# A change to a kernel

A Trainium2 kernel in raw Bass. Each change is traced through the code before it is run; then its result is given, and at the end why.

## The inputs

The reference program's inputs, by name, type and shape:

~~~text
x: float32 [4, 512, 256]
ctx_1024: float32 [4, 512, 256]
g_xattn: float32 [2]
g_ffn: float32 [2]
L0_xattn_W_q: float32 [256, 256]
L0_xattn_W_k: float32 [256, 256]
L0_xattn_W_v: float32 [256, 256]
L0_xattn_W_o: float32 [256, 256]
L0_ffn_scores: float32 [1024, 8]
L0_ffn_expert_weights: float32 [1024, 2]
L0_ffn_expert_indices: int32 [1024, 2]
L0_ffn_w1: float32 [8, 256, 1024]
L0_ffn_w2: float32 [8, 1024, 256]
L0_ffn_bias: float32 [256]
L1_xattn_Wq: float32 [256, 256]
L1_xattn_bq: float32 [256]
L1_xattn_Wk: float32 [256, 256]
L1_xattn_bk: float32 [256]
L1_xattn_Wv: float32 [256, 256]
L1_xattn_bv: float32 [256]
L1_xattn_Wo: float32 [256, 256]
L1_xattn_bo: float32 [256]
L1_ffn_w_gate: float32 [768, 256]
L1_ffn_w_up: float32 [768, 256]
L1_ffn_w_down: float32 [256, 768]
~~~

## The kernel

This version passes the check below. Parts that the changes do not touch are left out, as marked.

~~~python
from contextlib import ExitStack
import numpy as np
# ... lines 3 to 8 stand in the diff
U16 = mybir.dt.uint16
U32 = mybir.dt.uint32
ALU = mybir.AluOpType
ACT = mybir.ActivationFunctionType
AX = mybir.AxisListType
P = 128
D = 256
KC = D // P
B, S = 4, 512
NT = B * S // P
TB = S // P
H, DK = 16, 16
G = 4
NG = H // G
# ... lines 23 to 28 left out
QF = 768
QC = QF // P
# ... lines 31 to 33 left out
ROWS = 6 * DK
RUNS = [(0, 3), (3, 2), (5, 1)]
MAGIC = 1.5 * 2.0 ** 23
ROOT_BITS = float(0x5f3759df)
QMAX = 32767.0
TINY = 1e-12
# ... lines 40 to 48 stand in the diff
        def sb(name, shape, dt=F32):
            return ctx.enter_context(nc.sbuf_tensor(name, shape, dt))
# ... lines 51 to 64 stand in the diff
        ones = sb("ones", [P, P])
        gates = sb("gates", [P, 4])
        tg = sb("tg", [P, 4])
        bias_row = sb("bias_row", [P, D])
# ... lines 69 to 77 left out
        MX = sb("MX", [P, 2, TB, G])
        MP = sb("MP", [P, TB, PARTS, G], BF16)
        MD = sb("MD", [P, TB, G])
        MR = sb("MR", [PARTS * G, 2, S], BF16)
        rden = sb("rden", [P, TB, G])
# ... lines 83 to 92 left out
        before = sb("before", [P, ROUTED, E])
# ... lines 94 to 102 left out
        cm = sb("cm", [P, 2])
        cmx = sb("cmx", [P, 64])
        table = sb("table", [P, 1])
        gcol = sb("gcol", [P, 2])
        gcol_int = sb("gcol_int", [P, 2], I16)
        gcol_steps = sb("gcol_steps", [P, 2], U16)
        ws = sb("ws", [P, 3, 3, QC * D // BLOCK])
# ... lines 110 to 112 left out
        ones_tile = sb("ones_tile", [P, PARTS * H * S // P], BF16)
        W1 = BIG[:, 0:E * KC * FF]
        W2 = BIG[:, E * KC * FF:2 * E * KC * FF]
        QS = BIG[:, 28672:32768].bitcast(BF16).rearrange("p (g h t) -> p g h t", g=NG, h=G)
        KS = KSt[:, :].rearrange("p (g h t) -> p g h t", g=NG, h=G)
        OALL = BIG[:, 24576:28672].rearrange("p (i n) -> p i n", i=NT)
        at = 0
        CT = BIG[:, at:at + 4096].rearrange("p (c t) -> p c t", c=KC); at += 4096
        XNT = BIG[:, at:at + 1024].rearrange("p (c t) -> p c t", c=KC); at += 1024
        PT = BIG[:, at:at + 3072].bitcast(BF16).rearrange("p (j r t) -> p j r t", j=4, r=PARTS); at += 3072
        VBS = BIG[:, at:at + B * TB * H * (DK + 1)].rearrange("p (b t h d) -> p b t h d", b=B, t=TB, h=H); at += B * TB * H * (DK + 1)
        VB_ONES = VBS.rearrange("p b t h d -> p (b t h) d")[:, :, DK:DK + 1]
        RB = BIG[:, at:at + 1024].rearrange("p (j t) -> p j t", j=2); at += 1024
        AW = BIG[:, at:at + 1536].rearrange("p (c n) -> p c n", c=3 * KC); at += 1536
        assert at <= E * KC * FF
        assert E * KC * FF <= 24576 - 3 * QC * D
# ... lines 129 to 135 stand in the diff
        ones_dram = nc.dram_tensor("ones_rows_kept", (PARTS, NG, G, S), BF16).ap()
        xs_dram = nc.dram_tensor("slot_rows", ((SLOT_TILES + 1) * P, D), F32).ap()
        ys_dram = nc.dram_tensor("slot_results", ((SLOT_TILES + 1) * P, D), F32).ap()
        x_in = [sem(f"x_in{b}") for b in range(B)]
# ... lines 140 to 155 left out
        dve_link = sem("dve_link")
# ... lines 157 to 224 left out
        qwt_ready = sem("qwt_ready")
        col_max = sem("col_max")
        max_spread = sem("max_spread")
        nx_ready = sem("nx_ready")
        nx_turned = sem("nx_turned")
        nxt_ready = sem("nxt_ready")
# ... lines 231 to 236 stand in the diff
        qw_step = sem("qw_step")
        up_int = sem("up_int")
        sig_round = sem("sig_round")
        gate_scaled = sem("gate_scaled")
        o_scaled = sem("o_scaled")
        sig_done = sem("sig_done")
        prod_done = sem("prod_done")
# ... lines 244 to 247 left out
        def moe_buffers():
            return dict(
# ... lines 250 to 252 left out
                w1=Pt[:, :].rearrange("p (q c n) -> p q c n", q=2, c=KC),
                ht=[OT[:, :, :].rearrange("p q t -> p (q t)").rearrange("p (c n) -> p c n", c=FC),
                    VS[:, :, :, :, :].rearrange("p g t h d -> p (g t h d)")[:, 0:FF].rearrange("p (c n) -> p c n", c=FC)],
                got=BIG[:, 24576:28672].rearrange("p (k i n) -> p k i n", k=TOPK, i=ROUTED),
            )
# ... lines 258 to 270 stand in the diff
            w = Q["raw"][:, k * QC * D:(k + 1) * QC * D]
            return w, w.rearrange("p (b n) -> p b n", n=BLOCK), QC * D // BLOCK
        M = moe_buffers()
        Q = quant_buffers()
        def bank(i, k=1):
            return PS[:, i:i + k, :].rearrange("p a b -> p (a b)")
        ST = [bank(0, 2), bank(2, 2)]
        PV = bank(6)
        RING = [bank(4), bank(5), bank(7)]
# ... lines 280 to 300 left out
        def qk_bank(c):
            return bank(2 + c)
        def value_rows(p):
            return VBS[:, p]
        def context(layer, p):
            b = ORDER[layer][p]
            return CT[:, :, b * S:(b + 1) * S]
        def weight(layer, which):
            return AW[:, which * KC:(which + 1) * KC, :]
        def normed(layer, p):
            return XN[:, TB * ORDER[layer][p]:TB * ORDER[layer][p] + TB, :]
        linked = [0]
        def link(eng, ins):
            linked[0] += 1
            ins.then_inc(dve_link, 1)
            eng.wait_ge(dve_link, linked[0])
        def wait(eng, s, value):
            if not isinstance(value, int) or value > 0:
                eng.wait_ge(s, value)
# ... lines 320 to 324 left out
        def over_tiles(eng, body, last=3):
# ... lines 326 to 328 left out
            for t in range(SLOT_TILES - last, SLOT_TILES):
                body(t // 2, t % 2, t)
        assert SLOT_TILES % 2 == 1
        def piece(ap, i):
# ... lines 333 to 342 stand in the diff
            return halves(Q["sig"][:, i % SIGS, :]) if i else gcol[:, 1:2]
# ... lines 344 to 352 stand in the diff
            return PS[:, 2 * (j % 2):2 * (j % 2) + 2, :]
        assert QC % 2 == 0 and PIECES == BANKS // 2
        W0_AT = 2 * TB + 2
        W2_AT = BANKS * 3 // 4
        PAIRS_SOON = 3
        def pairs_at(i):
            if i <= PAIRS_SOON:
                return range(i - 1, i) if i > 0 else ()
            return range(i - 2, i - 1) if PAIRS_SOON + 1 < i <= PIECES else ()
        def tokens(i):
            return Q["gate"][:, :, i * P:(i + 1) * P]
        ORDER = [[0, 1, 2, 3], [2, 3, 0, 1]]
        FFN_A, FFN_B = range(0, 10), range(10, NT)
        FFN_PARTS = {"ffn_a": FFN_A, "ffn_b": FFN_B}
        ACT_B = range(13, NT)
        def x_tiles(some):
            return [x_tile(1, i) for i in some]
        def x_tile(layer, i):
            return TB * ORDER[layer][i // TB] + i % TB
# ... lines 372 to 387 left out
        def load_context(eng, layer, p):
            b = ORDER[layer][p]
# ... lines 390 to 397 left out
        def _(sp):
            def store_part(layer, kind, p, c):
# ... lines 400 to 402 left out
                for half in range(2):
                    sp.dma_start(qk_dram[layer, which, p, 2 * c + half].rearrange("r p t -> p r t"),
                                 PT[half * G * DK:(half + 1) * G * DK, j, :, :]).then_inc(part_out[j], 16)
# ... lines 406 to 511 left out
            def load_v(layer, b, g):
                sp.dma_start(VS[:, g], v_dram[layer, b, :, :, G * g:G * g + G, :]).then_inc(v_stack[g], 16)
# ... lines 514 to 530 left out
            def load_x(b):
                sp.dma_start(X[:, TB * b:TB * b + TB, :], io["x"][b]).then_inc(x_in[b], 16)
# ... lines 533 to 542 left out
            sp.dma_start(WO[:, :, :], io["attn_w"][0, 3]).then_inc(wo_in, 16)
# ... lines 544 to 564 left out
            sp.dma_start(WO[:, :, :], io["attn_w"][1, 3]).then_inc(wo_in, 16)
# ... lines 566 to 589 left out
            for i in range(NT):
                sp.wait_ge(y_final, i + 1)
                sp.dma_start(out[i // TB, (i % TB) * P:(i % TB + 1) * P, :], X[:, i, :]).then_inc(stored, 16)
            sp.wait_ge(stored, 16 * NT)
        @block.gpsimd
        def _(gp):
# ... lines 596 to 599 left out
            gp.memset(magic[:, 0:1], MAGIC).then_inc(gp_consts, 1)
            gp.memset(magic[:, 1:2], -MAGIC).then_inc(gp_consts, 1)
# ... lines 602 to 617 left out
            def low_part(layer, kind, p, c):
                gp.wait_ge(mid_done, made(layer, kind, p, c) + 1)
                gp.tensor_tensor(part_of(kind, p, c, 2), RB[:, c, :], part_of(kind, p, c, 1), ALU.subtract).then_inc(lo_done, 1)
# ... lines 621 to 657 left out
            def split_max(n, g):
# ... lines 659 to 661 left out
                wait(gp, max_turned, s)
                gp.tensor_tensor(MP[:, :, 0, :], MX[:, q, :, :], zero, ALU.subtract).then_inc(max_link, 1)
                gp.wait_ge(max_link, 3 * s + 1)
                gp.tensor_tensor(MD[:, :, :], MX[:, q, :, :], MP[:, :, 0, :], ALU.subtract).then_inc(max_link, 1)
                gp.wait_ge(max_link, 3 * s + 2)
                gp.tensor_tensor(MP[:, :, 1, :], MD[:, :, :], zero, ALU.subtract).then_inc(max_link, 1)
                gp.wait_ge(max_link, 3 * s + 3)
                gp.tensor_tensor(MP[:, :, 2, :], MD[:, :, :], MP[:, :, 1, :], ALU.subtract).then_inc(max_parts, 1)
            def route_tiles():
                steps = 0
                gp.wait_ge(ranks_taken, 1)
                gp.memset(before[:, 0, :], 0.0).then_inc(tile_sums, 1)
                for i in range(1, ROUTED):
                    steps += 1
                    gp.wait_ge(tile_sums, steps)
                    gp.tensor_tensor(before[:, i, :], before[:, i - 1, :], totals[:, i - 1, :], ALU.add).then_inc(tile_sums, 1)
                gp.wait_ge(tile_sums, ROUTED)
                gp.tensor_tensor(rt[0][:, :], before[:, ROUTED - 1, :], totals[:, ROUTED - 1, :], ALU.add).then_inc(tile_sums, 1)
                gp.wait_ge(tile_sums, ROUTED + 1)
                gp.tensor_scalar(rt[1][:, :], rt[0][:, :], 1.0 / P, (P - 1) / (2.0 * P), ALU.mult, ALU.add).then_inc(tile_sums, 1)
                gp.wait_ge(tile_sums, ROUTED + 2)
                gp.tensor_scalar(rt[1][:, :], rt[1][:, :], MAGIC, 1.0, ALU.add, ALU.mult).then_inc(tile_sums, 1)
                gp.wait_ge(tile_sums, ROUTED + 3)
                gp.tensor_scalar(rt[1][:, :], rt[1][:, :], -MAGIC, 1.0, ALU.add, ALU.mult).then_inc(tile_sums, 1)
            def route_upto():
                gp.wait_ge(tile_sums, ROUTED + 4)
                gp.tensor_copy(upto[:, 0:1], rt[1][:, 0:1]).then_inc(tile_sums, 1)
                for e in range(1, E):
                    gp.wait_ge(tile_sums, ROUTED + 4 + e)
                    gp.tensor_tensor(upto[:, e:e + 1], upto[:, e - 1:e], rt[1][:, e:e + 1], ALU.add).then_inc(tile_sums, 1)
# ... lines 692 to 701 left out
            def load_experts(n, g, first, last):
                if last:
                    load_w2(gp, g, w2_in)
                elif not first:
                    load_w1(NG * (n - 1) + g)
                elif g == 0:
                    route_tiles()
                elif g == 3:
                    route_upto()
                elif g == 2:
# ... lines 712 to 715 left out
                elif g == 1:
# ... lines 717 to 730 left out
            for i in range(NT):
                if i == 0:
                    gp.wait_ge(x_upd, NT)
                gp.tensor_tensor(X[:, i, :], X[:, i, :], bias_row[:, :], ALU.add).then_inc(biased, 1)
# ... lines 735 to 737 left out
            gp.wait_ge(tg_bias, 3)
            gp.wait_ge(xn_ready, NORMS_BEFORE_FFN)
            def add_bias(n, g, first, last):
                for i in range(TB * g, TB * g + TB) if first else ():
# ... lines 742 to 748 stand in the diff
                scale = ws[:, k, 1, 0:nb].unsqueeze(2).to_broadcast([P, nb, BLOCK])
                gp.tensor_tensor(wb, wb, factor, ALU.mult).then_inc(qw_step, 1)
                for first, op0, second, op1 in ((MAGIC, ALU.add, 1.0, ALU.mult),
                                                (MAGIC + 7.0, ALU.min, MAGIC - 8.0, ALU.max),
                                                (-MAGIC, ALU.add, 1.0, ALU.mult)):
                    steps += 1
                    gp.wait_ge(qw_step, steps)
                    gp.tensor_scalar(w, w, first, second, op0, op1).then_inc(qw_step, 1)
# ... lines 757 to 762 stand in the diff
            load_weight(act, 0, 2, awv_in)
            load_context(act, 0, 1)
            load_weight(act, 0, 0, awq_in)
            load_context(act, 0, 2)
# ... lines 767 to 773 left out
            def high_part(layer, kind, p, c):
                act.wait_ge(qk_done, made(layer, kind, p, c) + 1)
                wait(act, part_out[slot(kind, p, c)], landed(layer, kind, p))
# ... lines 777 to 779 left out
                else:
                    act.activation(part_of(kind, p, c, 0), qk_bank(c), ACT.Copy).then_inc(hi_done, 1)
            def middle_part(layer, kind, p, c):
                act.wait_ge(r_done, made(layer, kind, p, c) + 1)
                act.activation(part_of(kind, p, c, 1), RB[:, c, :], ACT.Copy).then_inc(mid_done, 1)
# ... lines 785 to 789 left out
            def copy_xnt(layer, p, c):
# ... lines 791 to 793 left out
                act.activation(XNT[:, c, :], bank(c), ACT.Copy).then_inc(xnt_evac, 1)
            def write_back(b):
                act.wait_ge(back_shift, 1)
                for i in range(TB * b, TB * b + TB):
                    act.activation(XN[:, i, :], X[:, i, :], ACT.Identity, scale=rstd[:, i:i + 1],
                                   bias=shift[:, i:i + 1]).then_inc(xn_ready, 1)
            def take_half(layer, p, half):
                act.wait_ge(v_done, 2 * (B * layer + p) + half + 1)
                act.activation(value_rows(p)[:, 2 * half:2 * half + 2, :, 0:DK].rearrange("p t h d -> p (t h) d"),
                               bank(6).rearrange("p (t d) -> p t d", d=DK), ACT.Copy).then_inc(v_taken, 1)
# ... lines 804 to 915 left out
            def copy_out(s, q):
                act.wait_ge(pv_done, 4 * (s + 1))
                wait(act, ot_turned, s - 1)
                act.activation(OT[:, q, :], PV, ACT.Copy).then_inc(ot_ready, 1)
            def copy_max(n, g, turned):
                act.wait_ge(max_turned, NG * n + g + 1)
                wait(act, max_rows[(g + 2) % NG], 16 * (n + g // 2))
                act.activation(MR[:, g % 2, :], turned[0:PARTS * G, 0:S // 2].bitcast(BF16),
                               ACT.Copy).then_inc(max_copied, 1)
# ... lines 925 to 927 left out
            def attention(layer):
                def batch(n, first, last):
                    for g in range(NG):
                        s = NG * n + g
                        for kc in range(TB):
                            u = 4 * s + kc
                            for half in range(2):
                                act.wait_ge(st_done, 2 * u + half + 1)
                                wait(act, pv_done, u - 1)
                                act.activation(PP[:, 2 * (kc % 2) + half, :, :].rearrange("p h t -> p (h t)"),
                                               ST[half], ACT.Exp, scale=DK ** -0.5).then_inc(exp_done, 1)
# ... lines 939 to 942 left out
                                load_max_rows(n + (g + 1) // NG, (g + 1) % NG)
                            if last and g >= 2:
                                copy_turned(layer, TB * (g - 2) + kc, 4)
                over_batches(act, layer, batch)
# ... lines 947 to 954 stand in the diff
                wait(act, out_done, t - 1)
                act.activation(TT[:, i % 2, :], bank(source)[:, 0:D], ACT.Copy).then_inc(on_evac, 1)
            def write_norm(some):
                for i in some:
                    t = x_tile(1, i)
                    act.activation(XF[:, t, :], X[:, t, :], ACT.Identity, scale=rstd[:, i:i + 1],
# ... lines 961 to 974 left out
            def expert_tile(m, q, t):
# ... lines 976 to 978 left out
                act.activation(M["ys"][:, q, :], bank(4 + q)[:, 0:D], ACT.Copy).then_inc(ys_ready, 1)
            def gelu(m, q, ahead, t):
                nq = (q + ahead) % 2
                for half in range(2):
                    act.wait_ge(h_done, 2 * (2 * m + q + ahead) + half + 1)
                    act.activation(M["ht"][nq][:, 4 * half:4 * half + 4, :].rearrange("p c n -> p (c n)"),
                                   bank(2 * nq + half), ACT.Gelu).then_inc(gelu_done, 1)
# ... lines 986 to 998 left out
            def copy_nx(p):
                b = ORDER[1][p]
                for c in range(KC):
                    act.wait_ge(nx_turned, KC * p + c + 1)
                    act.activation(Q["xt"][:, c, b * S:(b + 1) * S], bank(p % 2 * 2 + c), ACT.Copy).then_inc(nxt_ready, 1)
# ... lines 1004 to 1013 left out
            for p in range(B):
                b = ORDER[1][p]
                for c in range(KC):
# ... lines 1017 to 1046 stand in the diff
                    wait(act, sig_round, i - SIGS)
                    act.activation(sig_piece(i - 1), whole_piece(i - 1), ACT.Sigmoid,
                                   scale=sc[:, S_G:S_G + 1]).then_inc(sig_done, 1)
                for j in pairs_at(i):
# ... lines 1051 to 1058 stand in the diff
            for i in range(NT):
                act.activation(tokens(i), tokens(i), ACT.Identity, scale=sc[:, F_O:F_O + 1],
                               bias=magic[:, 0:1]).then_inc(o_scaled, 1)
        @block.vector
        def _(dve):
            def route_slots():
# ... lines 1065 to 1069 left out
                dve.tensor_tensor(slots[:, :, :], hot[:, :, 0, :], hot[:, :, 1, :], ALU.add).then_inc(onehots, 1)
# ... lines 1071 to 1075 left out
            def route_places():
                dve.wait_ge(tile_sums, ROUTED + 4 + E)
                link(dve, dve.tensor_tensor(rt[2][:, :], upto[:, :], rt[1][:, :], ALU.subtract))
                link(dve, dve.tensor_scalar(rt[3][:, :], rt[2][:, :], float(P), None, ALU.mult))
                link(dve, dve.tensor_tensor(place[:, :, :], place[:, :, :], before[:, :, :], ALU.add))
                link(dve, dve.tensor_tensor(place[:, :, :], place[:, :, :],
                                            rt[3][:, :].unsqueeze(1).to_broadcast([P, ROUTED, E]), ALU.add))
                for k in range(TOPK):
                    link(dve, dve.tensor_tensor(picked[:, :, :], place[:, :, :], hot[:, :, k, :], ALU.mult))
                    link(dve, dve.tensor_reduce(posf[:, k, :], picked[:, :, :], AX.X, ALU.add))
                    if k == 0:
                        link(dve, dve.tensor_tensor(place[:, :, :], place[:, :, :], hot[:, :, 0, :], ALU.add))
                dve.tensor_copy(pos_i[:, :, :], posf[:, :, :]).then_inc(placed, 1)
            def route_experts():
                dve.tensor_copy(tile_f[:, :], tile_no[:, :])
                link(dve, dve.memset(ex[0][:, :], 0.0))
                for e in range(E):
                    link(dve, dve.scalar_tensor_tensor(ex[(e + 1) % 2][:, :], tile_f[0:1, :], upto[0:1, e:e + 1],
                                                       ex[e % 2][:, :], ALU.is_ge, ALU.add))
# ... lines 1095 to 1106 left out
            def norm_var(name):
# ... lines 1108 to 1111 left out
                dve.tensor_scalar(ve[:, cols], mv[:, cols, 1], EPS, None, ALU.add).then_inc(ln_var, 1)
# ... lines 1113 to 1132 left out
            def moe_writes(name):
                for i in NORM_TILES[name]:
                    dve.tensor_scalar(XN_MOE[:, i, :], X[:, i, :], mv[:, i, 0:1], rstd[:, i:i + 1],
                                      ALU.subtract, ALU.mult).then_inc(xn_ready, 1)
# ... lines 1137 to 1144 left out
            def norm_shift(name):
                cols = norm_cols(name)
                dve.scalar_tensor_tensor(shift[:, cols], mv[:, cols, 0], -1.0, rstd[:, cols],
                                         ALU.mult, ALU.mult).then_inc(ln_rstd, 1)
# ... lines 1149 to 1151 left out
            def rest_of(layer, kind, p, c):
                at = made(layer, kind, p, c)
                dve.wait_ge(hi_done, at + 1)
                wait(dve, lo_done, at - 1)
                if layer:
                    dve.scalar_tensor_tensor(RB[:, c, :], qk_bank(c), bias_of(kind, c),
                                             part_of(kind, p, c, 0), ALU.add, ALU.subtract).then_inc(r_done, 1)
                else:
                    dve.tensor_tensor(RB[:, c, :], qk_bank(c), part_of(kind, p, c, 0),
                                      ALU.subtract).then_inc(r_done, 1)
# ... lines 1162 to 1164 left out
            def low_part(layer, kind, p, c):
                dve.wait_ge(mid_done, made(layer, kind, p, c) + 1)
                dve.tensor_tensor(part_of(kind, p, c, 2), RB[:, c, :], part_of(kind, p, c, 1),
                                  ALU.subtract).then_inc(lo_done, 1)
# ... lines 1169 to 1171 left out
            def back_root():
                root_norm("back")
                dve.scalar_tensor_tensor(shift[:, 0:ROUTED], mv[:, 0:ROUTED, 0], -1.0, rstd[:, 0:ROUTED],
                                         ALU.mult, ALU.mult).then_inc(back_shift, 1)
            def add_value_bias():
                dve.wait_ge(value_bias, 1)
                dve.scalar_tensor_tensor(bias_row[:, :], RING[0][:, 0:D], tg[:, 1:2], bias_row[:, :],
                                         ALU.mult, ALU.add).then_inc(tg_bias, 1)
            def norm_writes(name, layer, p, tiles):
                for i in tiles:
                    dve.tensor_scalar(normed(layer, p + (i - tiles[0]) // TB)[:, (i - tiles[0]) % TB, :], X[:, i, :],
                                      mv[:, i, 0:1], rstd[:, i:i + 1], ALU.subtract, ALU.mult).then_inc(xn_ready, 1)
# ... lines 1184 to 1278 left out
            def maxima(n, g, some):
                wait(dve, max_parts, NG * n + g - 1)
# ... lines 1281 to 1284 left out
            def normalise(s, n, g, turned):
                dve.wait_ge(ot_turned, s + 1)
                o = turned.rearrange("p (t h d) -> p t h d", t=TB, h=G)
                dve.reciprocal(rden[:, :, :], o[:, :, :, DK]).then_inc(rden_ready, 1)
                dve.wait_ge(rden_ready, s + 1)
                to = BIG[:, bass.ds(24576 + n * (TB * D), TB * D)].rearrange("p (t n) -> p t n", t=TB)
                dve.tensor_tensor(to[:, :, g * G * DK:(g + 1) * G * DK].rearrange("p t (h d) -> p t h d", h=G),
                                  o[:, :, :, 0:DK], rden[:, :, :].unsqueeze(3).to_broadcast([P, TB, G, DK]),
                                  ALU.mult).then_inc(o_ready, 1)
# ... lines 1294 to 1355 left out
            def update(layer, i, source):
# ... lines 1357 to 1360 left out
                dve.scalar_tensor_tensor(X[:, tile, :], bank(source)[:, 0:D], tg[:, layer:layer + 1], X[:, tile, :],
                                         ALU.mult, ALU.add).then_inc(x_upd, 1)
# ... lines 1363 to 1368 left out
            def stage_w1(m, q, ahead):
                t = 2 * m + q + ahead
                p = (q + ahead) % 2
                wait(dve, h_done, 2 * t - 2)
# ... lines 1373 to 1381 left out
            dve.tensor_scalar(bias_row[:, :], bias_row[:, :], tg[:, 2:3], None, ALU.mult).then_inc(tg_bias, 1)
            tail(0)
            def slots_turned(m, q, ahead):
                dve.wait_ge(xs_turned, 2 * m + q + ahead + 1)
                dve.tensor_copy(M["xst"][:, (q + ahead) % 2, :],
                                bank(6 + (q + ahead) % 2)[:, 0:D]).then_inc(xst_ready, 1)
# ... lines 1388 to 1390 left out
            def expert_tile(m, q, t):
# ... lines 1392 to 1399 left out
                elif t == SLOT_TILES - 5:
                    dve.wait_ge(ab_in, AB_IN)
                    dve.tensor_scalar(bias_row[:, :], TGBO[:, :], tg[:, 1:2], None, ALU.mult).then_inc(tg_bias, 1)
# ... lines 1403 to 1407 left out
            def combine(i):
# ... lines 1409 to 1411 left out
                dve.scalar_tensor_tensor(X[:, i, :], y1, ewt[:, i, 1:2], X[:, i, :],
                                         ALU.mult, ALU.add).then_inc(combined, 1)
            prep_second()
            attention(1)
            def col_abs_max(column, first, count):
                return dve.tensor_reduce(cmx[:, column:column + 1],
                                         XF[:, first:first + count, :].rearrange("p i n -> p (i n)"), AX.X, ALU.max,
                                         apply_absolute_value=True)
# ... lines 1420 to 1450 left out
            for i in range(FFN_B[0], ACT_B[0]):
                norm_write(XF, x_tile(1, i), i).then_inc(xf_dve, 1)
# ... lines 1453 to 1458 left out
            dve.tensor_reduce(cm[:, 0:1], cmx[:, 0:4], AX.X, ALU.max).then_inc(col_max, 1)
            spread_max(0, 7)
            link(dve, dve.tensor_scalar(sc[:, S_X:S_X + 1], sc[:, A_MAX:A_MAX + 1], 1.0 / QMAX, TINY, ALU.mult, ALU.max))
            dve.reciprocal(sc[:, F_X:F_X + 1], sc[:, S_X:S_X + 1]).then_inc(scales, 1)
            for p in range(B):
# ... lines 1464 to 1497 stand in the diff
                return dve.tensor_reduce(cmx[:, j:j + 1], src, AX.XY, ALU.max, apply_absolute_value=True)
            def product(i):
                dve.wait_ge(sig_round, i + 1)
                if i == 0:
                    last = dve.scalar_tensor_tensor(cmx[:, 32:33], steps_piece(0), 1.0 / SIG_STEPS, whole_piece(0),
                                                    ALU.mult, ALU.mult)
                else:
                    last = dve.tensor_tensor_reduce(gate_piece(i), steps_piece(i), whole_piece(i), -1.0 / SIG_STEPS, 0.0,
                                                    ALU.mult, ALU.max, cmx[:, 32 + i:33 + i])
                return last.then_inc(prod_done, 1)
            for i in range(PIECES + 1):
                dve.wait_ge(sig_done, i + 1)
                dve.tensor_scalar(steps_piece(i), sig_piece(i), SIG_STEPS, None, ALU.mult).then_inc(sig_round, 1)
# ... lines 1511 to 1513 left out
            dve.wait_ge(prod_done, PIECES + 1)
            dve.tensor_reduce(cm[:, 0:1], cmx[:, 32:33 + PIECES], AX.X, ALU.max).then_inc(col_max, 1)
            link(dve, pair_max(PIECES - 1))
            dve.tensor_reduce(cm[:, 1:2], cmx[:, 0:PIECES], AX.X, ALU.max).then_inc(col_max, 1)
            spread_max(2, 7)
            next_scale(0, sc[:, S_G:S_G + 1], S_2, F_2).then_inc(scales, 1)
            spread_max(3, 6)
            next_scale(0, sc[:, S_X:S_X + 1], S_U, F_U).then_inc(scales, 1)
            for i in range(PIECES + 1):
                if i < PIECES:
# ... lines 1524 to 1530 stand in the diff
                                             apply_absolute_value=True)
            link(dve, last)
            dve.tensor_reduce(cm[:, 0:1], cmx[:, 0:PIECES], AX.X, ALU.max).then_inc(col_max, 1)
            link(dve, dve.tensor_tensor(sc[:, UNIT:UNIT + 1], sc[:, S_2:S_2 + 1], sc[:, S_U:S_U + 1], ALU.mult))
            spread_max(4, 7)
            next_scale(0, sc[:, UNIT:UNIT + 1], S_O, F_O).then_inc(scales, 1)
            link(dve, dve.scalar_tensor_tensor(sc[:, OUT_F:OUT_F + 1], sc[:, S_O:S_O + 1], -1.0, tg[:, 3:4],
                                               ALU.mult, ALU.mult))
            for i in range(NT + 4):
                if i < NT:
                    dve.wait_ge(o_scaled, i + 1)
                    dve.tensor_scalar(tokens(i), tokens(i), MAGIC, None, ALU.subtract).then_inc(o_int, 1)
                if i >= 4:
                    j = i - 4
                    dve.wait_ge(dn_done, j + 1)
                    dve.scalar_tensor_tensor(X[:, j, :], bank(j % 4)[:, 0:D], sc[:, OUT_F:OUT_F + 1], X[:, j, :],
                                             ALU.mult, ALU.add).then_inc(y_final, 1)
        @block.tensor
        def _(pe):
            def keep_busy(count, to):
                for _ in range(count):
                    pe.matmul(to, ones[:, :], ones[:, :], start=True, stop=True)
# ... lines 1553 to 1560 left out
            def value_bias_out():
# ... lines 1562 to 1564 left out
                for c in range(KC):
                    last = pe.matmul(RING[0][:, 0:D], BQK[:, 2 * KC + c:2 * KC + c + 1].to_broadcast([P, P]), WO[:, c, :],
                                     start=(c == 0), stop=(c == KC - 1))
                last.then_inc(value_bias, 1)
            def prep_first():
                pe.wait_ge(awk_in, 16)
                pe.wait_ge(ct_in[ORDER[0][0]], CONTEXT_IN[0])
# ... lines 1572 to 1577 left out
                pe.wait_ge(ct_in[ORDER[0][1]], 16)
# ... lines 1579 to 1594 left out
                pe.wait_ge(ct_in[ORDER[0][2]], 16)
# ... lines 1596 to 1617 left out
                pe.wait_ge(ct_in[ORDER[0][3]], 16)
# ... lines 1619 to 1658 left out
            def prep_second():
# ... lines 1660 to 1662 left out
                pe.wait_ge(ct_in[ORDER[1][0]], CONTEXT_IN[ORDER[1][0]] + 16)
# ... lines 1664 to 1670 left out
                pe.wait_ge(ct_in[ORDER[1][1]], CONTEXT_IN[ORDER[1][1]] + 16)
# ... lines 1672 to 1685 left out
                pe.wait_ge(ct_in[ORDER[1][2]], CONTEXT_IN[ORDER[1][2]] + 16)
# ... lines 1687 to 1698 left out
                pe.wait_ge(ct_in[ORDER[1][3]], CONTEXT_IN[ORDER[1][3]] + 16)
# ... lines 1700 to 1743 left out
            def turn_x(layer, p, c):
# ... lines 1745 to 1750 left out
                wait(pe, xnt_evac, KC * (n - 1) + c + 1 if n else 0)
# ... lines 1752 to 1755 left out
            def key_step(layer, p, c, kc):
                if kc == 0:
                    wait(pe, r_done, made(layer, "k", p, c) - 1)
# ... lines 1759 to 1781 left out
            def value_steps(layer, p, some):
                n = B * layer + p
                for t in some:
                    if t % 2 == 0:
                        wait(pe, v_taken, 2 * n + t // 2)
# ... lines 1787 to 1794 left out
            def max_scores(n, g, some, max_before=None, out_before=None):
                for i in some:
# ... lines 1797 to 1803 left out
                    else:
                        wait(pe, max_taken, 16 * (NG * n + g) + ring_before(i))
# ... lines 1806 to 1816 left out
            def key_scores(s, n, g, kc, half):
                if kc == 0 and half == 0:
                    pe.wait_ge(max_rows[g], 16 * (n + 1))
                wait(pe, exp_done, 2 * (4 * s + kc) + half - 1)
# ... lines 1821 to 1825 left out
            def values(s, n, g, kc):
                pe.wait_ge(exp_done, 2 * (4 * s + kc) + 2)
                if kc == 0:
                    pe.wait_ge(v_stack[g], 16 * (n + 1))
                    wait(pe, ot_ready, s)
# ... lines 1831 to 1884 left out
            def turn_weight(k, a, to):
                if a == 0:
                    pe.wait_ge(qw_ready, k + 1)
                if k == 0:
                    pe.wait_ge(o_ready, 2 * NG * B)
                    wait(pe, qwt_ready, a - 1)
                else:
                    pe.wait_ge(x_upd, 2 * NT)
                    pe.wait_ge(qwt_ready, 3 * k)
# ... lines 1894 to 1945 left out
            def turn_slots(m, q, ahead):
                p = (q + ahead) % 2
                pe.wait_ge(xs_in[p], 16 * (m + (q + ahead) // 2 + 1))
                wait(pe, xst_ready, 2 * m + q + ahead - 1)
# ... lines 1950 to 1952 left out
            def hidden(m, q, ahead):
# ... lines 1954 to 1957 left out
                for half in range(2):
                    wait(pe, gelu_done, 2 * t + half - 3)
# ... lines 1960 to 1965 left out
            def expert_tile(m, q, t):
# ... lines 1967 to 1973 left out
                wait(pe, ys_ready, n - 1)
                for c in range(FC):
                    last = pe.matmul(bank(4 + q)[:, 0:D], M["ht"][q][:, c, :],
# ... lines 1977 to 1979 left out
            keep_busy(14, bank(0)[:, 0:P])
# ... lines 1981 to 1996 left out
            def turn_nx(p, act_ones, dve_ones):
                pe.wait_ge(xf_act, act_ones)
                wait(pe, xf_dve, dve_ones)
                for c in range(KC):
                    wait(pe, nxt_ready, KC * (p - 2) + c + 1 if p > 1 else 0)
                    for t in range(TB):
                        last = pe.transpose(bank(p % 2 * 2 + c)[:, t * P:(t + 1) * P],
                                            XF[:, TB * ORDER[1][p] + t, c * P:(c + 1) * P], identf[:, :])
# ... lines 2005 to 2011 left out
            def spread_max(r, column, to):
                pe.wait_ge(col_max, r + 1)
                pe.matmul(bank(to)[:, 0:P], cm[:, column:column + 1].to_broadcast([P, P]), identf[:, :],
                          start=True, stop=True).then_inc(max_spread, 1)
            spread_max(0, 0, 7)
# ... lines 2017 to 2038 stand in the diff
                        turn_weight(2, a, 4 + a)
                if k == BANKS:
                    spread_max(1, 0, 7)
            spread_max(2, 0, 7)
            spread_max(3, 1, 6)
            pe.wait_ge(prod_done, 2 * PIECES - 2)
            keep_busy(20, bank(5)[:, 0:P])
            spread_max(4, 0, 7)
            keep_busy(8, bank(5)[:, 0:P])
            pe.wait_ge(qwt_ready, 9)
            for i in range(NT):
                pe.wait_ge(o_int, i + 1)
# ... lines 2051 to 2058 stand in the diff
          "w_gate", "w_up", "w_down")
def layout(inputs):
    a = {k: np.ascontiguousarray(v) for k, v in inputs.items()}
    def by_step(w):
        return np.ascontiguousarray(w.reshape(w.shape[:-1] + (NG, G, DK)).swapaxes(-1, -2)).reshape(w.shape)
# ... lines 2064 to 2087 left out
def kernel(**inputs):
# ... lines 2089 to 2094 left out
    out = nc.dram_tensor("out_x", (B, S, D), F32, kind="ExternalOutput").ap()
# ... lines 2096 to 2098 left out
~~~

## The check

Each version is built for the chip and then run in the instruction-level simulator with its race detector on. The run must end, and the outputs must be finite and agree with the reference within bounds. A version can fail by a data race, a semaphore race, a deadlock, NaN or inf, wrong values, a read of memory that it has not written, or a refusal by the build. The simulator fills memory that was never written with NaN and refuses most reads of bytes that still belong to an earlier tile. The race detector takes semaphore waits and drains, with what follows from them, as order. Queue order serves between TensorE's matmuls and transposes, except in the row-tile case below; on another engine it does not order a compute instruction's write after an earlier compute instruction's read, whatever the distance. It also counts as data races, when nothing orders them, two engines on one PSUM bank and 32-partition quadrant, reads included; two matmuls from different row tiles of one tiling mode into one bank and quadrant; and two Pool instructions in which different Q7 cores both read or both write the same 16 partitions, the cores being counted from each operand's start partition. A wait on an engine's compute instruction covers its earlier compute instructions. Most reads of SBUF or PSUM bytes last written under another tensor's name are refused, padding included.

## Change 1, to the kernel above

~~~diff
--- before.py
+++ after.py
@@ -3,6 +3,7 @@
 import concourse.bass as bass
 from concourse import mybir
 F32 = mybir.dt.float32
+F32R = mybir.dt.float32r
 BF16 = mybir.dt.bfloat16
 I32 = mybir.dt.int32
 I16 = mybir.dt.int16
@@ -40,9 +41,10 @@
 A_MAX, S_X, F_X, S_U, F_U, S_G, F_G, S_2, F_2, S_O, F_O, OUT_F, UNIT, T0, T1 = (0, *range(2, 16))
 PIECES = QC * 2
 BANKS = QC * B
-SIGS = 4
+SIGS = 2
+WHOLES = 4
 SIG_STEPS = 65536.0
-STEPS = 3
+STEPS = 2
 UPS = 8
 def build_program(nc, io, out):
     with ExitStack() as ctx:
@@ -51,14 +53,17 @@
         def sem(name):
             return ctx.enter_context(nc.semaphore(name))
         PS = ctx.enter_context(nc.psum_tensor("PS", [P, 8, 512], F32))
-        BIG = sb("BIG", [P, 32768])
-        KSt = sb("KSt", [P, 4 * G * S], BF16)
-        Pt = sb("Pt", [P, 4096])
+        with nc.sbuf_tensor("BIG", [P, 32768], F32) as BIG, nc.sbuf_tensor("KSt", [P, 4 * G * S], BF16) as KSt, \
+                nc.sbuf_tensor("Pt", [P, 4096], F32) as Pt, nc.sbuf_tensor("VS", [P, NG, TB, G, DK + 1], F32) as VS, \
+                nc.sbuf_tensor("OT", [P, 2, S], F32) as OT, nc.sbuf_tensor("TT", [P, 2, D], F32) as TT, \
+                nc.sbuf_tensor("WO", [P, KC, D], F32) as WO:
+            pass
+        WG = sb("WG", [P, 2, 2, KC, QF], F32R)
+        sb("over_weights", [P, 32768 - 4 * KC * QF])
+        XH = sb("XH", [P, KC, B * S], F32R)
+        XL = sb("XL", [P, KC, B * S], F32R)
+        late = sb("late", [P, QC * D + 1024 * SIGS])
         X = sb("X", [P, NT, D])
-        VS = sb("VS", [P, NG, TB, G, DK + 1])
-        OT = sb("OT", [P, 2, S])
-        TT = sb("TT", [P, 2, D])
-        WO = sb("WO", [P, KC, D])
         identf = sb("identf", [P, P])
         identb = sb("identb", [P, P], BF16)
         upper = sb("upper", [P, P])
@@ -129,7 +134,7 @@
         k32 = KSt[:, :].bitcast(F32)
         XN = Pt[:, :].rearrange("p (i n) -> p i n", i=NT)
         XN_MOE = k32[:, 0:ROUTED * D].rearrange("p (i n) -> p i n", i=ROUTED)
-        XF = BIG[:, 3 * QC * D:3 * QC * D + NT * D].rearrange("p (i n) -> p i n", i=NT)
+        XF = BIG[:, 6144:6144 + NT * D].rearrange("p (i n) -> p i n", i=NT)
         PP = Pt[:, :].rearrange("p (q h t) -> p q h t", q=4, h=2)
         qk_dram = nc.dram_tensor("qk_parts", (2, 2, B, NG, PARTS, G * DK, S), BF16).ap()
         v_dram = nc.dram_tensor("v_rows", (2, B, P, TB, H, DK + 1), F32).ap()
@@ -231,6 +236,11 @@
         ug_done = sem("ug_done")
         ug_copied = sem("ug_copied")
         up_copied = sem("up_copied")
+        qw_split = sem("qw_split")
+        split_step = sem("split_step")
+        x_low = sem("x_low")
+        x_low_late = sem("x_low_late")
+        x_whole = sem("x_whole")
         scales = sem("scales")
         q_magic = sem("q_magic")
         w_scales = sem("w_scales")
@@ -258,13 +268,13 @@
         def quant_buffers():
             return dict(
                 raw=BIG[:, 24576 - 3 * QC * D:24576],
-                wt=BIG[:, 0:3 * QC * D],
-                up=BIG[:, 16896:29184].rearrange("p (c t) -> p c t", c=QC),
-                gate=BIG[:, 4608:16896].rearrange("p (c t) -> p c t", c=QC),
-                xt=KSt[:, :].bitcast(F32).rearrange("p (c t) -> p c t", c=KC),
-                sig=Pt[:, :].rearrange("p (q n) -> p q n", q=SIGS),
-                whole=BIG[:, 29184:29184 + 512 * SIGS].bitcast(I16).rearrange("p (q n) -> p q n", q=SIGS),
-                steps=BIG[:, 31232:31232 + 512 * STEPS].bitcast(U16).rearrange("p (q n) -> p q n", q=STEPS),
+                wt=[BIG[:, 28672:28672 + QC * D], BIG[:, 30208:30208 + QC * D], late[:, 0:QC * D]],
+                up=BIG[:, 18432:18432 + 1024 * (PIECES - 1)].rearrange("p (q n) -> p q n", q=PIECES - 1),
+                gate=BIG[:, 6144:18432].rearrange("p (c t) -> p c t", c=QC),
+                xt=BIG[:, 24576:28672].rearrange("p (c t) -> p c t", c=KC),
+                sig=late[:, QC * D:QC * D + 1024 * SIGS].rearrange("p (q n) -> p q n", q=SIGS),
+                whole=BIG[:, 29696:29696 + 512 * WHOLES].bitcast(I16).rearrange("p (q n) -> p q n", q=WHOLES),
+                steps=BIG[:, 31744:31744 + 512 * STEPS].bitcast(U16).rearrange("p (q n) -> p q n", q=STEPS),
                 ups=KSt[:, :].bitcast(I16).rearrange("p (q n) -> p q n", q=UPS),
             )
         def quant_weight(k):
@@ -333,10 +343,6 @@
             p, c = divmod(2 * i, QC)
             b = ORDER[1][p]
             return ap[:, c:c + 2, b * S:(b + 1) * S]
-        def ug_place(k):
-            p, c = divmod(k, QC)
-            b = ORDER[1][p]
-            return Q["gate"][:, c, b * S:(b + 1) * S]
         def gate_piece(i):
             return piece(Q["gate"], i - 1) if i else gcol[:, 0:1]
         def sig_piece(i):
@@ -344,9 +350,11 @@
         def halves(ap):
             return ap.rearrange("p (a n) -> p a n", a=2)
         def whole_piece(i):
-            return halves(Q["whole"][:, i % SIGS, :]) if i else gcol_int[:, 0:1]
+            return halves(Q["whole"][:, i % WHOLES, :]) if i else gcol_int[:, 0:1]
         def steps_piece(i):
             return halves(Q["steps"][:, i % STEPS, :]) if i else gcol_steps[:, 0:1]
+        def up_piece(i):
+            return halves(Q["up"][:, i, :])
         def ups_piece(i):
             return halves(Q["ups"][:, i % UPS, :])
         def pair_banks(j):
@@ -742,7 +750,8 @@
                     gp.tensor_tensor(X[:, i, :], X[:, i, :], bias_row[:, :], ALU.add).then_inc(biased, 1)
             attention(1, add_bias)
             steps = 0
-            for k in range(3):
+            def quantise(k):
+                nonlocal steps
                 gp.wait_ge(w_scales, k + 1)
                 w, wb, nb = quant_weight(k)
                 factor = ws[:, k, 2, 0:nb].unsqueeze(2).to_broadcast([P, nb, BLOCK])
@@ -757,6 +766,28 @@
                 steps += 1
                 gp.wait_ge(qw_step, steps)
                 gp.tensor_tensor(wb, wb, scale, ALU.mult).then_inc(qw_ready, 1)
+            def split_weight(k):
+                high, low = [WG[:, r, k, :, :].rearrange("p c n -> p (c n)") for r in range(2)]
+                gp.wait_ge(qwt_ready, 3 * k + 3)
+                gp.tensor_scalar(high, Q["wt"][k], 1.0, 1.0, ALU.mult, ALU.mult).then_inc(split_step, 1)
+                gp.wait_ge(split_step, k + 1)
+                gp.tensor_tensor(low, Q["wt"][k], high.bitcast(F32), ALU.subtract).then_inc(qw_split, 1)
+            def split_x(p):
+                b = ORDER[1][p]
+                for c in range(KC):
+                    ap = Q["xt"][:, c, b * S:(b + 1) * S]
+                    gp.wait_ge(nx_ready, KC * p + c + 1)
+                    gp.tensor_scalar(ap, ap, -MAGIC, 1.0, ALU.add, ALU.mult).then_inc(x_whole, 1)
+                    gp.wait_ge(x_whole, KC * (p - 1) + c + 1)
+                    gp.tensor_tensor(XL[:, c, b * S:(b + 1) * S], ap, XH[:, c, b * S:(b + 1) * S].bitcast(F32),
+                                     ALU.subtract).then_inc(x_low_late, 1)
+            quantise(0)
+            quantise(1)
+            split_weight(0)
+            for p in range(1, B):
+                split_x(p)
+            quantise(2)
+            split_weight(1)
         @block.scalar
         def _(act):
             load_first_context(act, 0)
@@ -947,8 +978,7 @@
                 copy_out(NG * B * (layer + 1) - 1, 1)
             def copy_weight(k, a, source):
                 act.wait_ge(qwt_turned, 3 * k + a + 1)
-                act.activation(Q["wt"][:, k * QC * D + a * 512:k * QC * D + a * 512 + 512], bank(source),
-                               ACT.Copy).then_inc(qwt_ready, 1)
+                act.activation(Q["wt"][k][:, a * 512:a * 512 + 512], bank(source), ACT.Copy).then_inc(qwt_ready, 1)
             def copy_turned(layer, i, source):
                 t = NT * layer + i
                 act.wait_ge(tro_done, t + 1)
@@ -1017,30 +1047,30 @@
                     ap = Q["xt"][:, c, b * S:(b + 1) * S]
                     act.activation(ap, ap, ACT.Identity, scale=sc[:, F_X:F_X + 1],
                                    bias=magic[:, 0:1]).then_inc(q_magic, 1)
-            def copy_banks(some):
-                for k in some:
-                    act.wait_ge(ug_done, k + 1)
-                    act.activation(ug_place(k), bank(k % 4), ACT.Copy).then_inc(ug_copied, 1)
-            copy_banks(range(4))
+            def copy_gates(some):
+                for j in some:
+                    act.wait_ge(ug_done, 2 * j + 2)
+                    act.activation(piece(Q["gate"], j), pair_banks(j), ACT.Copy).then_inc(ug_copied, 1)
+            copy_gates(range(2))
             for a in range(3):
                 copy_weight(1, a, 4 + a)
             act.activation(table[:, :], magic[:, 0:1], ACT.Sigmoid)
-            copy_banks(range(4, W2_AT))
+            copy_gates(range(2, W2_AT // 2))
             for a in range(3):
                 copy_weight(2, a, 4 + a)
-            copy_banks(range(W2_AT, BANKS))
+            copy_gates(range(W2_AT // 2, PIECES))
             def copy_pair(j):
                 act.wait_ge(ug_done, BANKS + 2 * j + 2)
-                act.activation(piece(Q["up"], j), pair_banks(j), ACT.Copy).then_inc(up_copied, 1)
+                act.activation(up_piece(j), pair_banks(j), ACT.Copy).then_inc(up_copied, 1)
             def scale_up(i):
                 act.wait_ge(scales, 4)
                 wait(act, prod_done, PIECES + 1 + i - UPS + 1 if i >= UPS else 0)
-                act.activation(ups_piece(i), piece(Q["up"], i) if i < PIECES - 1 else pair_banks(i), ACT.Copy,
+                act.activation(ups_piece(i), up_piece(i) if i < PIECES - 1 else pair_banks(i), ACT.Copy,
                                scale=sc[:, F_U:F_U + 1]).then_inc(up_int, 1)
             act.wait_ge(scales, 2)
             for i in range(PIECES + 2):
                 if i <= PIECES:
-                    wait(act, prod_done, i - SIGS + 1)
+                    wait(act, prod_done, i - WHOLES + 1)
                     act.activation(whole_piece(i), gate_piece(i), ACT.Copy, scale=sc[:, F_G:F_G + 1]).then_inc(gate_int, 1)
                 if i > 0:
                     act.wait_ge(gate_int, i)
@@ -1051,8 +1081,8 @@
                     copy_pair(j)
             act.wait_ge(scales, 3)
             for i in range(PIECES):
-                wait(act, prod_done, PIECES + 1 + i - SIGS + 1 if i >= SIGS else 0)
-                act.activation(whole_piece(i + SIGS), piece(Q["gate"], i), ACT.Copy,
+                wait(act, prod_done, PIECES + 1 + i - WHOLES + 1 if i >= WHOLES else 0)
+                act.activation(whole_piece(i + WHOLES), piece(Q["gate"], i), ACT.Copy,
                                scale=sc[:, F_2:F_2 + 1]).then_inc(gate_scaled, 1)
                 scale_up(i)
             act.wait_ge(scales, 5)
@@ -1464,34 +1494,40 @@
                 b = ORDER[1][p]
                 for c in range(KC):
                     dve.wait_ge(q_magic, KC * p + c + 1)
-                    ap = Q["xt"][:, c, b * S:(b + 1) * S]
-                    dve.tensor_scalar(ap, ap, MAGIC, None, ALU.subtract).then_inc(nx_ready, 1)
+                    ap, high = Q["xt"][:, c, b * S:(b + 1) * S], XH[:, c, b * S:(b + 1) * S]
+                    dve.tensor_scalar(high, ap, MAGIC, None, ALU.subtract).then_inc(nx_ready, 1)
+                    if p == 0:
+                        dve.wait_ge(nx_ready, c + 1)
+                        dve.scalar_tensor_tensor(XL[:, c, b * S:(b + 1) * S], ap, MAGIC, high.bitcast(F32),
+                                                 ALU.subtract, ALU.subtract).then_inc(x_low, 1)
             weight_scales(2)
-            def bank_max(k):
-                dve.wait_ge(ug_copied, k + 1)
-                return dve.tensor_reduce(cmx[:, k:k + 1], ug_place(k),
-                                         AX.X, ALU.max, apply_absolute_value=True)
+            def gate_source(j):
+                return piece(Q["gate"], j) if j < PIECES - 1 else pair_banks(j)
+            def gate_max(j):
+                return dve.tensor_reduce(cmx[:, j:j + 1], gate_source(j), AX.XY, ALU.max, apply_absolute_value=True)
             def next_scale(col, unit, s_, f_):
                 link(dve, dve.tensor_tensor(sc[:, T0:T0 + 1], sc[:, A_MAX + col:A_MAX + col + 1], unit, ALU.mult))
                 link(dve, dve.tensor_scalar(sc[:, s_:s_ + 1], sc[:, T0:T0 + 1], 1.0 / QMAX, TINY, ALU.mult, ALU.max))
                 link(dve, dve.reciprocal(sc[:, T1:T1 + 1], sc[:, s_:s_ + 1]))
                 return dve.tensor_tensor(sc[:, f_:f_ + 1], sc[:, T1:T1 + 1], unit, ALU.mult)
-            def bank_top(k):
-                return dve.tensor_reduce(cmx[:, BANKS + k:BANKS + k + 1], ug_place(k), AX.X, ALU.max)
-            for k in range(BANKS):
-                last = bank_max(k)
-                if k < BANKS - 1:
-                    bank_top(k)
+            def gate_top(j):
+                dve.tensor_reduce(cmx[:, PIECES + j:PIECES + j + 1], gate_source(j), AX.XY, ALU.max)
+            for j in range(PIECES):
+                if j < PIECES - 1:
+                    dve.wait_ge(ug_copied, j + 1)
+                else:
+                    dve.wait_ge(ug_done, BANKS)
+                gate_top(j)
+                last = gate_max(j)
             link(dve, last)
-            dve.tensor_reduce(cm[:, 0:1], cmx[:, 0:BANKS], AX.X, ALU.max).then_inc(col_max, 1)
-            link(dve, bank_top(BANKS - 1))
-            dve.tensor_reduce(gcol[:, 0:1], cmx[:, BANKS:2 * BANKS], AX.X, ALU.max)
+            dve.tensor_reduce(cm[:, 0:1], cmx[:, 0:PIECES], AX.X, ALU.max).then_inc(col_max, 1)
+            dve.tensor_reduce(gcol[:, 0:1], cmx[:, PIECES:2 * PIECES], AX.X, ALU.max)
             spread_max(1, 7)
             next_scale(0, sc[:, S_X:S_X + 1], S_G, F_G).then_inc(scales, 1)
             def pair_max(j):
                 if j < PIECES - 1:
                     dve.wait_ge(up_copied, j + 1)
-                    src = piece(Q["up"], j)
+                    src = up_piece(j)
                 else:
                     dve.wait_ge(ug_done, 2 * BANKS)
                     src = pair_banks(j)
@@ -1524,7 +1560,7 @@
                     ap = piece(Q["gate"], i)
                     dve.wait_ge(gate_scaled, i + 1)
                     dve.wait_ge(up_int, i + 1)
-                    dve.tensor_tensor(ap, whole_piece(i + SIGS), ups_piece(i), ALU.mult).then_inc(prod_done, 1)
+                    dve.tensor_tensor(ap, whole_piece(i + WHOLES), ups_piece(i), ALU.mult).then_inc(prod_done, 1)
                 if i > 0:
                     dve.wait_ge(prod_done, PIECES + 1 + i)
                     last = dve.tensor_reduce(cmx[:, i - 1:i], piece(Q["gate"], i - 1), AX.XY, ALU.max,
@@ -2017,22 +2053,32 @@
             for a in range(3):
                 turn_weight(1, a, 4 + a)
             pe.wait_ge(nxt_ready, KC * B)
-            wt = Q["wt"]
             for k in range(2 * BANKS):
                 c, p, w = k % QC, k // QC % B, k // BANKS
                 b = ORDER[1][p]
-                if 4 <= k < BANKS + 4:
-                    pe.wait_ge(ug_copied, k - 3)
-                elif k >= 4 and k % 2 == 0:
-                    pe.wait_ge(up_copied, (k - BANKS) // 2 - 1)
-                if k == BANKS:
-                    pe.wait_ge(qwt_ready, 6)
+                if k >= 4 and k % 2 == 0:
+                    if k < BANKS + 4:
+                        pe.wait_ge(ug_copied, k // 2 - 1)
+                    else:
+                        pe.wait_ge(up_copied, (k - BANKS) // 2 - 1)
+                    if k == BANKS + 2:
+                        pe.wait_ge(col_max, 2)
+                if k % BANKS == 0:
+                    pe.wait_ge(qw_split, w + 1)
                 for kc in range(KC):
                     if k < BANKS and c == 0:
                         pe.wait_ge(nx_ready, KC * p + kc + 1)
-                    at = w * QC * D + kc * QF + c * P
-                    last = pe.matmul(bank(k % 4), wt[:, at:at + P], Q["xt"][:, kc, b * S:(b + 1) * S],
-                                     start=(kc == 0), stop=(kc == KC - 1))
+                    for r in range(2):
+                        pe.matmul(bank(k % 4), WG[:, r, w, kc, c * P:(c + 1) * P], XH[:, kc, b * S:(b + 1) * S],
+                                  start=(kc == 0 and r == 0), stop=False)
+                for kc in range(KC):
+                    if k < BANKS and c == 0:
+                        if p == 0:
+                            pe.wait_ge(x_low, kc + 1)
+                        else:
+                            pe.wait_ge(x_low_late, KC * (p - 1) + kc + 1)
+                    last = pe.matmul(bank(k % 4), WG[:, 0, w, kc, c * P:(c + 1) * P], XL[:, kc, b * S:(b + 1) * S],
+                                     start=False, stop=(kc == KC - 1))
                 last.then_inc(ug_done, 1)
                 if k == W2_AT - 1:
                     for a in range(3):
@@ -2051,8 +2097,7 @@
                 if i >= 4:
                     pe.wait_ge(y_final, i - 3)
                 for c in range(QC):
-                    at = 2 * QC * D + c * D
-                    last = pe.matmul(bank(i % 4)[:, 0:D], Q["gate"][:, c, i * P:(i + 1) * P], wt[:, at:at + D],
+                    last = pe.matmul(bank(i % 4)[:, 0:D], Q["gate"][:, c, i * P:(i + 1) * P], Q["wt"][2][:, c * D:(c + 1) * D],
                                      start=(c == 0), stop=(c == QC - 1))
                 last.then_inc(dn_done, 1)
 _NAMES = ("x", "ctx_t", "gates", "attn_w", "attn_bqk", "attn_bvo", "expert_indices", "expert_weights", "moe_bias", "w1", "w2",
~~~

### Trace

**Step 1. Inventory, in diff order.**
- `F32R` is added. `SIGS` goes 4 to 2, `WHOLES = 4` is new, and `STEPS` goes 3 to 2.
- BIG, KSt, Pt, VS, OT, TT and WO are allocated in a `with` that closes. WG, `over_weights`, XH, XL and `late` are then placed at the same addresses.
- XF moves to BIG word 6144.
- Five semaphores are added: `qw_split`, `split_step`, `x_low`, `x_low_late`, `x_whole`.
- `quant_buffers`: wt becomes three pieces, and up, gate, xt, sig, whole and steps move.
- `ug_place` goes, `whole_piece` uses `WHOLES`, and `up_piece` is new.
- Pool: `quantise`, `split_weight`, `split_x` and a new call order.
- ACT: `copy_weight` target; `copy_gates` copies bank pairs; `up_piece` and `WHOLES` in the loops.
- DVE: XH and XL writes; gate maxima per pair, the last one read from PSUM.
- PE: new waits, three F32R products per contraction chunk, and wt[2] in the down product.

**Step 2. Sizes and aliasing.**
Old group per partition: 131072 + 16384 + 16384 + 4352 + 4096 + 2048 + 2048 = 176384 bytes. WG has 2·2·2·768 = 6144 words and `over_weights` has 26624, together BIG exactly. XH has 4096 words and covers KSt; XL covers Pt. `late` has 1536 + 2048 = 3584 words, 14336 bytes, against 12544 bytes for VS to WO. Growth is 1792 bytes, and the total cannot be formed. WG lies on BIG words 0 to 6143, and both XF (6144 to 10239) and gate (6144 to 18431) start after it. No name mix appears in the new reads: each of WG, XH, XL and late is written under its own name first.

**Step 3. Weights on Pool.**
`split_weight(0)` waits `qwt_ready` 3, writes high with `split_step` 1, waits 1, then reads `high.bitcast(F32)` and raises `qw_split`. The second call waits `qwt_ready` 6 and `split_step` 2. `steps` is set in the Pool body, so `nonlocal steps` resolves. Both operands are in SBUF, which Pool may touch. wt[0] is at 28672 to 30207, inside old QS. `turn_weight(0)` waits `o_ready` 2*NG*B before anything is copied there, so the scores have been used.

**Step 4. Activations.**
For p=0, c=0, DVE writes XH, waits `nx_ready` 1, then writes XL as (ap - MAGIC) - high and raises `x_low` 1. c=1 uses 2. For p=1, Pool waits `nx_ready` 3 before rewriting `ap`, so the DVE read is over. It raises `x_whole`, waits 1 for c=0 and 2 for c=1, and raises `x_low_late`. At p=3, c=1 the values are `nx_ready` 8, `x_whole` 6 and `x_low_late` 6; PE waits KC*2+2 = 6. These agree. Pool reaches `quantise(2)` only after these, and DVE needs nothing from Pool in that loop, so there is no cycle.

**Step 5. Does whole overwrite wt[1] too soon?**
whole is 29696 to 31743; its slot 1 begins at 30208, the first word of wt[1]. ACT writes it after `scales` 2. `spread_max(1, 0, 7)` is issued at k = 24 after PE has passed `pe.wait_ge(qw_split, w + 1)` with value 2. DVE waits for that spread before raising `scales`. The Pool read of wt[1] is therefore complete, through a longer chain than the ACT lines show.

**Step 6. Does up overwrite live inputs?**
up pieces 0 to 10 end at 29696, over raw, xt and the front of wt[0]. `copy_pair` waits `ug_done` above 24, which follows `qw_split` 2 and all `x_low_late` waits in PE. The splits have read xt, wt[0] and wt[1]. raw's third part was turned at k = 17, before those matmuls on PE. `ups` lies over XH, but `scales` 4 follows `ug_done` 48, when XH is no longer read.

**Step 7. PSUM ring at the gate phase.**
BANKS = 24, PIECES = 12. k=4 waits `ug_copied` 1, covering banks 0 and 1. k=12 waits 5. k=24 waits 11, so pair 10 has left banks 0 and 1. k=26 waits 12 and `col_max` 2 before banks 2 and 3 are reused. The writer is held off both readers. Each bank's first matmul alone has `start=True`, and the last XL product stops the group. This accumulation is sound.

**Step 8. Are the two readers of the last gate pair kept apart?**
W2_AT = 18, so ACT runs `copy_gates(range(W2_AT // 2, PIECES))`, j = 9, 10, 11. For j=11:
`act.wait_ge(ug_done, 2 * j + 2)` is 24, then `act.activation(piece(Q["gate"], j), pair_banks(j), ACT.Copy)` reads `PS[:, 2:4, :]`.

DVE for j = 0 waits `ug_copied` 1 and reads SBUF; j = 10 waits 11 and reads SBUF. For j = 11 the branch is `dve.wait_ge(ug_done, BANKS)`, also 24, and `gate_source(11)` gives `pair_banks(j)`, again `PS[:, 2:4, :]`. `gate_top(11)` and `gate_max(11)` both read it.

Both engines use banks 2 and 3 on all four quadrants. Could an earlier wait order them? DVE has seen `ug_copied` 11, which covers ACT's copies only through j=10. ACT's copy of j=11 waits on nothing DVE raises after its reads. Its completion gives `ug_copied` 12, which DVE never awaits before reading. The opposite direction is absent as well: `scales` 2 comes after ACT's copy. The "PSUM — Partial Sum Buffer" page of the Trainium skill says that ScalarE and VectorE reads of one bank and quadrant collide, two reads included. This is a conflict that nothing orders.

**Step 9. Comparison with the up phase.**
`pairs_at` yields j = 0 to 10 only, so ACT does not copy up pair 11. `pair_max(11)` reads PSUM alone, and `scale_up(11)` reads it after `scales` 4. That place is ordered; the gate place has the extra ACT copy.

**Step 10. Remaining places.**
cmx columns 0 to 11 and 12 to 23 stay below 32. `gate_top(11)` precedes `last`, whose link covers it before the `gcol` reduction. With SIGS = 2, `wait(act, sig_round, i - SIGS)` scales with the count. For STEPS = 2, the `product` call order is in lines left out. F32R operands are written as F32R by DVE or Pool before PE reads them, with 512 moving columns and 128 stationary ones. Whether five more semaphores fit is not shown.

**Step 11. Weighing.**
The ACT copy and DVE reductions of gate pair 11 start from the same `ug_done` 24 with no edge between them, on every schedule. No printed line suggests an earlier build refusal or a deadlock. The race detector should report a PSUM bank conflict on banks 2 and 3 near the end of the gate phase.

Verdict before the run: it fails with a data race (chance of passing: 5 in 100).

### Result

The version failed with a data race.

~~~text
PsumBankConflict: PSUM bank conflict (core 0): Activation READ(PS) and the earlier DVE READ(PS) both use PSUM bank 2, partitions 0-31, and nothing orders them: the earlier instruction is DVE instruction #1051 and engine Activation is only synchronized with DVE instructions through #1027.
Prior Instruction I-5514 : DVE TensorReduce out=[dt.float32@cmx_set+11:[[64, 128], [1, 1]]] in=[dt.float32@PS_set+1024:[[4096, 128], [512, 2], [1, 512]]] op=AluOpType.max axis=AxisListType.XY apply_absolute_value=True  update:S[dve_link]++1
Current Instruction I-3083 : ACT Activation wait:S[ug_done]>=24 out=[dt.float32@BIG_set+14848:[[32768, 128], [2048, 2], [1, 512]]] in=[dt.float32@PS_set+1024:[[4096, 128], [1, 1024]], 0, 1, 0] func=ActivationFunctionType.Copy  update:S[ug_copied]++1
~~~

## Trying a fix

Step 8 found this fault: ACT I-3083, waiting only `ug_done` 24, copies gate pair 11 from `PS_set+1024`, bank 2. DVE I-5514, #1051, is `gate_max(11)` there; ACT is synchronized through #1027 only. ACT must wait for `col_max` 2, which follows the linked reductions.

~~~diff
--- before.py
+++ after.py
@@ -1051,4 +1051,6 @@
                 for j in some:
                     act.wait_ge(ug_done, 2 * j + 2)
+                    if j == PIECES - 1:
+                        act.wait_ge(col_max, 2)
                     act.activation(piece(Q["gate"], j), pair_banks(j), ACT.Copy).then_inc(ug_copied, 1)
             copy_gates(range(2))
~~~

The second `col_max` increment follows `link(dve, last)`, which covers both PSUM reductions, so the copy starts after them. DVE needs only `ug_copied` 11 and `ug_done` 24 to get there; hence no cycle. PE still waits for `ug_copied` 12 at k=26. The third increment follows the second through the spread, so the count is safe. The main risk is a hidden fault around two `STEPS` slots, whose product calls are left out. Chance of passing: 85 in 100.

The patched version passed the check.

The pass confirms that waiting for `col_max` 2 orders ACT's copy of gate pair 11 after DVE's reads, and that the feared fault in the `STEPS` slots did not appear; the patched version was not run on a chip. It cures the fault and keeps DVE's direct PSUM read. The overlap with the two reductions that it takes away was the fault itself; beyond that, the copy also waits for the short `cm` reduction. The printed lines show no second place to mend.

## Why change 1 failed

The rule is in the check and in the PSUM page: two engines on one bank and quadrant conflict where nothing orders them, reads included. Before the change `bank_max` waited for `ug_copied` and read `ug_place(k)` in SBUF, so in the gate phase only ACT read these banks. On a chip, overlapping ScalarE and VectorE reads raise `PSUM_COLLISION` and mostly return wrong data; the shared trigger makes an overlap likely; not run.

The trace in hindsight. The forecast of the trace was right, and by the true cause. Step 8 decided it, and step 9 rightly separates the up phase, where the PSUM readers of the last pair are ordered.

Step 10 left the `product` call order and the semaphore total to unprinted lines, and step 2 could not form the space total. The failing run reached the simulator, which settles that the build accepted the space, the semaphores and the F32R operands. The patched version passed, so no second fault stood behind the first under this check.

To carry over. When a reduction is moved to read PSUM directly, check whether another engine still uses that bank with no wait between the two; two reads of one bank and quadrant by different engines need an order between them too.
